# Transformer layer: mixed embeddings, eight-head attention, layer norms, top-1 expert feed-forward

A Trainium2 kernel in raw Bass, and a series of changes to it. Each change is traced through the code, then its result is given.

Eight batches of 512 tokens pass through a software pipeline whose bodies run from i = -2 to B; i = 1 to 5 is a hardware loop and the rest is unrolled. In each body of 32 steps, Tensor computes scores, transposed scores, context and the projections of neighbouring batches, Vector drains PSUM and computes norms and routing, and Scalar applies Exp, Ln and Gelu. Pool gathers embedding rows and, in `mix`, combines expert outputs into `res`, while sync copies between SBUF buffers by DMA and stores `res` to `out`. Semaphores with cumulative counts per batch order everything; `filled` and `emptied` hand the two shared PSUM banks from one use to the next through `claim`.

## The inputs

The reference program's inputs, by name, type and shape:

~~~text
x: int32 [8, 512]
L0_tok_E0: float32 [25000, 75]
L0_tok_E1: float32 [25000, 75]
L0_tok_W0: float32 [75, 64]
L0_tok_b0: float32 [64]
L0_tok_W1: float32 [75, 64]
L0_tok_b1: float32 [64]
L0_tok_Wa: float32 [64, 1]
L0_tok_ba: float32 [1]
L0_attn_Q: float32 [8, 32, 64]
L0_attn_K: float32 [8, 32, 64]
L0_attn_VO: float32 [8, 64, 64]
L0_ffn_W1: float32 [64, 256]
L0_ffn_b1: float32 [256]
L0_ffn_Wg: float32 [256, 8]
L0_ffn_bg: float32 [8]
L0_ffn_Wd: float32 [8, 256, 64]
L0_ffn_bd: float32 [8, 64]
~~~

## The kernel

This version passes the check below.

~~~python
from contextlib import ExitStack
import numpy as np
import concourse.bass as bass
from concourse import mybir
FP32 = mybir.dt.float32
FP32R = mybir.dt.float32r
INT32 = mybir.dt.int32
ALU = mybir.AluOpType
ACT = mybir.ActivationFunctionType
AX = mybir.AxisListType
B, T, C = 8, 512, 64
VOCAB, EMB = 25000, 75
H, R = 8, 32
HID, NE = 256, 8
P = 128
J = T // P
HG = P // R
G = H // HG
M = HID // P
NT = H * J
GT = HG * J
LEAD = NT - 8
S_BANKS, ST_BANKS, P_BUFS = 3, 2, 4
EPS = 1e-5
SHARED = [("ctx_t", -1), ("q1", 1), ("k1", 1), ("x2_t", -1), ("hid0", -1), ("hid1", -1), ("row1", 0), ("gate", -1),
          ("y0", -1), ("y1", -1), ("y2", -1), ("y3", -1), ("v1a", 1), ("v1b", 1),
          ("e0_t", 2), ("e1_t", 2), ("proj", 2), ("proj_t", 2), ("row0", 1), ("x_t", 2),
          ("q0", 2), ("k0", 2), ("v0a", 2), ("v0b", 2)]
POS = {name: n for n, (name, _) in enumerate(SHARED)}
LINKS = {"alpha": 9, "ln1": 7, "ln2": 7, "h1": 1, "row": 4, "gate": 7}
def real(b):
    return not isinstance(b, int) or 0 <= b < B
def at_least(eng, sem, value):
    if not isinstance(value, int) or value > 0:
        eng.wait_ge(sem, value)
def lm_tower(nc, tokens, emb, W0, b0, W1, b1, Wa, ba, QT, KT, VOT, fW1, fb1, Wg, bg, WdT, bd, out):
    ctx = ExitStack()
    with ctx:
        def sb(name, shape, dt=FP32):
            return ctx.enter_context(nc.sbuf_tensor(name, shape, dt))
        def pb(name):
            return ctx.enter_context(nc.psum_tensor(name, [P, 512], FP32))
        def sem(name):
            return ctx.enter_context(nc.semaphore(name))
        ident = sb("ident", [P, P])
        emb_w = sb("emb_w", [EMB, 2, C])
        emb_b = sb("emb_b", [P, 1])
        wa = sb("wa", [P, C])
        ba_s = sb("ba_s", [P, 1])
        w_raw = sb("w_raw", [P, 256 + 256 + 512 + 256])
        w_hi = sb("w_hi", [P, 1280], FP32R)
        w_lo = sb("w_lo", [P, 1280], FP32R)
        QO, KO, VO_, FO = 0, 256, 512, 1024
        fb1_s = sb("fb1_s", [P, M])
        wg = sb("wg", [P, M, NE])
        bg_s = sb("bg_s", [P, NE])
        wd = sb("wd", [P, M, NE * C])
        bd_s = sb("bd_s", [P, NE * C])
        rank = sb("rank", [P, NE])
        half = sb("half", [P, J])
        idx = sb("idx", [P, J], INT32)
        rows = sb("rows", [P, J, 2 * EMB])
        rows_t = sb("rows_t", [EMB, 2, T])
        proj = sb("proj", [P, T])
        lw = sb("lw", [P, J * 2, C])
        logit = sb("logit", [P, J, 2])
        lmax = sb("lmax", [P, J])
        alpha = sb("alpha", [P, J, 2])
        lsum = sb("lsum", [P, J])
        h_now = sb("h_now", [P, J, C])
        h_all = sb("h_all", [P, B, J * C])
        mean = [sb(f"mean{n}", [P, J]) for n in range(2)]
        cent = [sb(f"cent{n}", [P, J, C]) for n in range(2)]
        sq = [sb(f"sq{n}", [P, J, C]) for n in range(2)]
        var = [sb(f"var{n}", [P, J]) for n in range(2)]
        rstd = [sb(f"rstd{n}", [P, J]) for n in range(2)]
        xs = [sb(f"xs{n}", [P, J, 2 * C], FP32R) for n in range(2)]
        xt = [sb(f"xt{n}", [P, T], FP32R) for n in range(2)]
        raw_q = [sb(f"raw_q{g}", [P, 2, T], FP32R) for g in range(G)]
        raw_k = [sb(f"raw_k{g}", [P, 2, T], FP32R) for g in range(G)]
        raw_v = [sb(f"raw_v{g}", [P, J, HG * C]) for g in range(G)]
        full_q = sb("full_q", [P, T])
        qst = sb("qst", [3 * R + 2, H, T], FP32R)
        kst = sb("kst", [3 * R + 2, H, T], FP32R)
        val = sb("val", [P, H, J, C])
        neg_max = sb("neg_max", [P, NT])
        den = sb("den", [P, NT])
        ln_den = sb("ln_den", [P, NT])
        shift = sb("shift", [P, J, HG])
        shift_s = sb("shift_s", [P, J, 2, HG], FP32R)
        shift_t = sb("shift_t", [2 * HG, T], FP32R)
        prob = sb("prob", [P, P_BUFS, T])
        ctx_s = sb("ctx_s", [P, T])
        h1 = sb("h1", [P, J, C])
        hid = sb("hid", [P, M, T])
        gl = sb("gl", [P, J, NE])
        gmax = sb("gmax", [P, J])
        gd = sb("gd", [P, J, NE])
        ge = sb("ge", [P, J, NE])
        gsum = sb("gsum", [P, J])
        gp = sb("gp", [P, J])
        geq = sb("geq", [P, J, NE])
        gtop = sb("gtop", [P, J])
        coef = sb("coef", [P, J, NE])
        yb = sb("yb", [P, 2, NE, C])
        yc = sb("yc", [P, NE, C])
        res = sb("res", [P, J, C])
        s_ps = [pb(f"s_ps{n}") for n in range(S_BANKS)]
        st_ps = [pb(f"st_ps{n}") for n in range(ST_BANKS)]
        ctx_ps = pb("ctx_ps")
        sh_ps = [pb(f"sh_ps{n}") for n in range(2)]
        def bank(name):
            return sh_ps[POS[name] % 2]
        w_loaded, w_split, const_ready = sem("w_loaded"), sem("w_split"), sem("const_ready")
        idx_loaded, rows_loaded, rows_free = sem("idx_loaded"), sem("rows_loaded"), sem("rows_free")
        filled = {name: sem(f"filled_{name}") for name, _ in SHARED}
        emptied = {name: sem(f"emptied_{name}") for name, _ in SHARED}
        alpha_in, alpha_exp = sem("alpha_in"), sem("alpha_exp")
        var_ready = [sem(f"var_ready{n}") for n in range(2)]
        rstd_ready = [sem(f"rstd_ready{n}") for n in range(2)]
        xs_ready = [sem(f"xs_ready{n}") for n in range(2)]
        stacked = [sem(f"stacked{h}") for h in range(H)]
        v_stored = [sem(f"v_stored{h}") for h in range(H)]
        s_done, max_done, s_exp = sem("s_done"), sem("max_done"), sem("s_exp")
        ln_done, shift_ready = sem("ln_done"), sem("shift_ready")
        shift_stored = [sem(f"shift_stored{g}") for g in range(G)]
        st_done, p_done, pv_done = sem("st_done"), sem("p_done"), sem("pv_done")
        ctx_read = sem("ctx_read")
        gate_in, gate_exp, coef_ready = sem("gate_in"), sem("gate_exp"), sem("coef_ready")
        y_used, res_ready, out_stored = sem("y_used"), sem("res_ready"), sem("out_stored")
        pool_step = sem("pool_step")
        pool_turn, sync_turn = sem("pool_turn"), sem("sync_turn")
        link_sem = {name: sem(f"link_{name}") for name in LINKS}
        STACK = 6 * 16
        N_W = 12 * 16 + 16 * 4
        block = ctx.enter_context(nc.Block())
        def s_tile(i, t):
            return (i, t + LEAD) if t < NT - LEAD else (i + 1, t + LEAD - NT)
        def lagged(i, t):
            return s_tile(i, t - 1) if t else (i, LEAD - 1)
        def wait_sync(sp, sema, value):
            at_least(sp, sema, value)
            if not isinstance(value, int):
                sp.sem_inc(sync_turn, 1)
        def load_idx(sp, b):
            wait_sync(sp, rows_loaded, 16 * J * b)
            sp.dma_start(idx[:, :], tokens[b, :].rearrange("(p j) -> p j", j=J)).then_inc(idx_loaded, 16)
        def stack_head(sp, b, h):
            g, r = h // HG, (h % HG) * R
            wait_sync(sp, emptied[f"q{g}"], b + 1)
            wait_sync(sp, emptied[f"k{g}"], b + 1)
            wait_sync(sp, st_done, NT * (b - 1) + J * (h + 1))
            for dst, src, slot, part in ((qst, raw_q, 0, 0), (qst, raw_q, 1, 0), (qst, raw_q, 2, 1),
                                         (kst, raw_k, 0, 0), (kst, raw_k, 1, 1), (kst, raw_k, 2, 0)):
                sp.dma_start(dst[slot * R:(slot + 1) * R, h, :].bitcast(FP32), src[g][r:r + R, part, :].bitcast(FP32)).then_inc(stacked[h], 16)
        def store_v(sp, b, h):
            g = h // HG
            wait_sync(sp, emptied[f"v{g}a"], b + 1)
            wait_sync(sp, emptied[f"v{g}b"], b + 1)
            wait_sync(sp, pv_done, NT // 2 * (b - 1) + J // 2 * (h + 1))
            c0 = (h % HG) * C
            sp.dma_start(val[:, h, :, :], raw_v[g][:, :, c0:c0 + C]).then_inc(v_stored[h], 16)
        def store_shift(sp, b, g):
            wait_sync(sp, emptied[f"row{g}"], b + 1)
            for part in range(2):
                sp.dma_start(qst[3 * R + part:3 * R + part + 1, g * HG:(g + 1) * HG, :].bitcast(FP32),
                             shift_t[part * HG:(part + 1) * HG, :].bitcast(FP32)).then_inc(shift_stored[g], 16)
        def store_out(sp, b):
            wait_sync(sp, res_ready, J * (b + 1))
            sp.dma_start(out[b, :, :].rearrange("(p j) c -> p (j c)", j=J), res[:, :, :].rearrange("p j c -> p (j c)")).then_inc(out_stored, 16)
        def sync_body(sp, i):
            for t in range(NT):
                if t == 2 and real(i):
                    store_v(sp, i, H - 1)
                if t % J == J - 1 and real(i + 1):
                    stack_head(sp, i + 1, t // J)
                if t % J == 2 and t >= 6 and real(i + 1):
                    store_v(sp, i + 1, t // J - 1)
                if t == 12 and real(i):
                    store_shift(sp, i, 1)
                if t == 0 and real(i + 2):
                    load_idx(sp, i + 2)
                if t == 21 and real(i - 1):
                    store_out(sp, i - 1)
                if t == 28 and real(i + 1):
                    store_shift(sp, i + 1, 0)
        @block.sync
        def _(sp):
            for half_ in range(2):
                p = slice(half_ * C, (half_ + 1) * C)
                for off, src in ((QO, QT), (KO, KT), (VO_, VOT), (FO, fW1)):
                    sp.dma_start(w_raw[p, off:off + src.shape[1]], src).then_inc(w_loaded, 16)
            sp.dma_start(emb_w[:, 0, :], W0).then_inc(w_loaded, 16)
            sp.dma_start(emb_w[:, 1, :], W1).then_inc(w_loaded, 16)
            sp.dma_start(emb_b[0:C, :], b0).then_inc(w_loaded, 16)
            sp.dma_start(emb_b[C:P, :], b1).then_inc(w_loaded, 16)
            sp.dma_start(wa[:, :], Wa.to_broadcast([P, C])).then_inc(w_loaded, 16)
            sp.dma_start(ba_s[:, :], ba.to_broadcast([P, 1])).then_inc(w_loaded, 16)
            sp.dma_start(fb1_s[:, :], fb1).then_inc(w_loaded, 16)
            sp.dma_start(wg[:, :, :], Wg.rearrange("(m p) e -> p m e", p=P)).then_inc(w_loaded, 16)
            sp.dma_start(bg_s[:, :], bg.to_broadcast([P, NE])).then_inc(w_loaded, 16)
            sp.dma_start(wd[:, :, :], WdT.rearrange("(m p) f -> p m f", p=P)).then_inc(w_loaded, 16)
            sp.dma_start(bd_s[:, :], bd.to_broadcast([P, NE * C])).then_inc(w_loaded, 16)
            for i in (-2, -1, 0):
                sync_body(sp, i)
            with sp.Fori(1, B - 2) as i:
                sync_body(sp, i)
            for i in (B - 2, B - 1, B):
                sync_body(sp, i)
            sp.wait_ge(out_stored, 16 * B)
        W_ALL = 16 * (8 + 11)
        def gather(pool, b):
            at_least(pool, idx_loaded, 16 * (b + 1))
            at_least(pool, filled["e1_t"], b)
            pool.sem_inc(pool_turn, 1)
            for j in range(J):
                nc.gpsimd.indirect_dma_start(out=rows[:, j, :], out_offset=None, in_=emb,
                                             in_offset=bass.IndirectOffsetOnAxis(ap=idx[:, j:j + 1], axis=0)
                                             ).then_inc(rows_loaded, 16)
        def inverse_std(pool, b, n):
            at_least(pool, var_ready[n], b + 1)
            nc.gpsimd.tensor_tensor(rstd[n][:, :], var[n][:, :], half[:, :], ALU.pow).then_inc(rstd_ready[n], 1)
        def mix(pool, b, j):
            at_least(pool, emptied[f"y{j}"], b + 1)
            at_least(pool, coef_ready, b + 1)
            k = 4 * (J * b + j)
            at_least(pool, res_ready, J * b + j)
            nc.gpsimd.tensor_tensor(yc[:, :, :], yb[:, j % 2, :, :], coef[:, j, :].unsqueeze(2).to_broadcast([P, NE, C]),
                                    ALU.mult).then_inc(pool_step, 1)
            pool.wait_ge(pool_step, k + 1)
            nc.gpsimd.tensor_tensor(yc[:, 0:4, :], yc[:, 0:4, :], yc[:, 4:8, :], ALU.add).then_inc(pool_step, 1)
            pool.wait_ge(pool_step, k + 2)
            nc.gpsimd.tensor_tensor(yc[:, 0:2, :], yc[:, 0:2, :], yc[:, 2:4, :], ALU.add).then_inc(pool_step, 1)
            pool.wait_ge(pool_step, k + 3)
            nc.gpsimd.tensor_tensor(yc[:, 0, :], yc[:, 0, :], yc[:, 1, :], ALU.add).then_inc(pool_step, 1)
            pool.wait_ge(pool_step, k + 4)
            at_least(pool, out_stored, 16 * b)
            nc.gpsimd.tensor_tensor(res[:, j, :], yc[:, 0, :], h1[:, j, :], ALU.add).then_inc(res_ready, 1)
        def pool_body(pool, i):
            if real(i + 2):
                gather(pool, i + 2)
            if real(i - 1):
                inverse_std(pool, i - 1, 1)
                for j in range(J):
                    mix(pool, i - 1, j)
            if real(i + 2):
                inverse_std(pool, i + 2, 0)
        @block.gpsimd
        def _(pool):
            nc.gpsimd.memset(ident[:, :], 0.0).then_inc(const_ready, 1)
            pool.wait_ge(const_ready, 1)
            nc.gpsimd.affine_select(out=ident[:, :], in_=ident[:, :], compare_op=ALU.not_equal, fill=1.0, base=0,
                                    pattern=[[-1, P]], channel_multiplier=1).then_inc(const_ready, 1)
            nc.gpsimd.iota(rank[:, :], pattern=[[-1, NE]], base=NE, channel_multiplier=0,
                           allow_small_or_imprecise_dtypes=True).then_inc(const_ready, 1)
            nc.gpsimd.memset(half[:, :], -0.5).then_inc(const_ready, 1)
            pool.wait_ge(const_ready, 4)
            nc.gpsimd.memset(kst[3 * R:3 * R + 2, :, :].bitcast(FP32), 1.0).then_inc(const_ready, 1)
            pool.wait_ge(const_ready, 5)
            for i in (-2, -1, 0):
                pool_body(pool, i)
            with pool.Fori(1, B - 2) as i:
                pool_body(pool, i)
            for i in (B - 2, B - 1, B):
                pool_body(pool, i)
        def exp_scores(act, b, n):
            at_least(act, max_done, NT * b + n + 1)
            ps = s_ps[n % S_BANKS]
            nc.scalar.activation(ps[:, :], ps[:, :], ACT.Exp, bias=neg_max[:, n:n + 1], scale=-1.0,
                                 accum_out=den[:, n:n + 1]).then_inc(s_exp, 1)
        def exp_probs(act, b, n):
            at_least(act, st_done, NT * b + n + 1)
            at_least(act, pv_done, NT // 2 * b + n // 2 - 1)
            nc.scalar.activation(prob[:, n % P_BUFS, :], st_ps[n % ST_BANKS][:, :], ACT.Exp, scale=-1.0).then_inc(p_done, 1)
        def log_sum(act, b, g):
            at_least(act, s_exp, NT * b + GT * (g + 1))
            nc.scalar.activation(ln_den[:, GT * g:GT * (g + 1)], den[:, GT * g:GT * (g + 1)], ACT.Ln).then_inc(ln_done, 1)
        def alpha_weights(act, b):
            at_least(act, alpha_in, b + 1)
            nc.scalar.activation(alpha[:, :, :], logit[:, :, :], ACT.Exp).then_inc(alpha_exp, 1)
        def gate_weights(act, b):
            at_least(act, gate_in, b + 1)
            nc.scalar.activation(ge[:, :, :], gd[:, :, :], ACT.Exp).then_inc(gate_exp, 1)
        def gelu(act, b, m):
            at_least(act, filled[f"hid{m}"], b + 1)
            nc.scalar.activation(hid[:, m, :], bank(f"hid{m}")[:, :], ACT.Gelu, bias=fb1_s[:, m:m + 1]).then_inc(emptied[f"hid{m}"], 1)
        def act_body(act, i):
            for t in range(NT):
                b, n = lagged(i, t)
                if real(b):
                    exp_scores(act, b, n)
                if real(i):
                    exp_probs(act, i, t)
                if t == 9 and real(i):
                    log_sum(act, i, 1)
                if t == 10 and real(i - 1):
                    for m in range(M):
                        gelu(act, i - 1, m)
                if t == 13 and real(i - 1):
                    gate_weights(act, i - 1)
                if t == 24 and real(i + 2):
                    alpha_weights(act, i + 2)
                if t == 25 and real(i + 1):
                    log_sum(act, i + 1, 0)
        @block.scalar
        def _(act):
            act.wait_ge(w_loaded, W_ALL)
            for i in (-2, -1, 0):
                act_body(act, i)
            with act.Fori(1, B - 2) as i:
                act_body(act, i)
            for i in (B - 2, B - 1, B):
                act_body(act, i)
        def links(dve, name, b):
            count = [0]
            def link(ins):
                count[0] += 1
                ins.then_inc(link_sem[name], 1)
                dve.wait_ge(link_sem[name], LINKS[name] * b + count[0])
                assert count[0] <= LINKS[name]
            return link
        V = nc.vector
        def wide(small, n):
            return small.unsqueeze(2).to_broadcast([P, J, n])
        def row_max(dve, b, n):
            at_least(dve, s_done, NT * b + n + 1)
            V.tensor_reduce(neg_max[:, n:n + 1], s_ps[n % S_BANKS][:, :], AX.X, ALU.min).then_inc(max_done, 1)
        def rows_out(dve, b):
            for n in range(2):
                at_least(dve, filled[f"e{n}_t"], b + 1)
                V.tensor_copy(rows_t[:, n, :], bank(f"e{n}_t")[0:EMB, :]).then_inc(emptied[f"e{n}_t"], 1)
        def proj_out(dve, b):
            at_least(dve, filled["proj"], b + 1)
            V.tensor_scalar(proj[:, :], bank("proj")[:, :], emb_b[:, 0:1], None, ALU.add).then_inc(emptied["proj"], 1)
        def mix_embeddings(dve, b):
            link = links(dve, "alpha", b)
            at_least(dve, filled["proj_t"], b + 1)
            ps = bank("proj_t")[:, :].rearrange("p (k c) -> p k c", c=C)
            lflat = logit[:, :, :].rearrange("p j n -> p (j n)")
            link(V.tensor_tensor(lw[:, :, :], ps, wa[:, :].unsqueeze(1).to_broadcast([P, 2 * J, C]), ALU.mult))
            link(V.tensor_reduce(lflat, lw[:, :, :], AX.X, ALU.add))
            link(V.tensor_scalar(lflat, lflat, ba_s[:, 0:1], None, ALU.add))
            link(V.tensor_reduce(lmax[:, :], logit[:, :, :], AX.X, ALU.max))
            V.tensor_tensor(logit[:, :, :], logit[:, :, :], wide(lmax[:, :], 2), ALU.subtract).then_inc(alpha_in, 1)
            at_least(dve, alpha_exp, b + 1)
            link(V.tensor_reduce(lsum[:, :], alpha[:, :, :], AX.X, ALU.add))
            link(V.reciprocal(lsum[:, :], lsum[:, :]))
            link(V.tensor_tensor(alpha[:, :, :], alpha[:, :, :], wide(lsum[:, :], 2), ALU.mult))
            aflat = alpha[:, :, :].rearrange("p j n -> p (j n)").unsqueeze(2).to_broadcast([P, 2 * J, C])
            V.tensor_tensor(lw[:, :, :], ps, aflat, ALU.mult).then_inc(emptied["proj_t"], 1)
            at_least(dve, emptied["proj_t"], b + 1)
            w4 = lw[:, :, :].rearrange("p (j n) c -> p j n c", n=2)
            h_b = h_all[:, b, :].rearrange("p (j c) -> p j c", c=C)
            link(V.tensor_tensor(h_b, w4[:, :, 0, :], w4[:, :, 1, :], ALU.add))
            link(V.tensor_tensor(h_now[:, :, :], w4[:, :, 0, :], w4[:, :, 1, :], ALU.add))
            layer_norm(dve, b, 0, h_now[:, :, :])
        def layer_norm(dve, b, n, x):
            link = links(dve, f"ln{n + 1}", b)
            link(V.tensor_reduce(mean[n][:, :], x, AX.X, ALU.add))
            link(V.tensor_scalar(mean[n][:, :], mean[n][:, :], 1.0 / C, None, ALU.mult))
            link(V.tensor_tensor(cent[n][:, :, :], x, wide(mean[n][:, :], C), ALU.subtract))
            link(V.tensor_tensor(sq[n][:, :, :], cent[n][:, :, :], cent[n][:, :, :], ALU.mult))
            link(V.tensor_reduce(var[n][:, :], sq[n][:, :, :], AX.X, ALU.add))
            V.tensor_scalar(var[n][:, :], var[n][:, :], 1.0 / C, EPS, ALU.mult, ALU.add).then_inc(var_ready[n], 1)
            at_least(dve, rstd_ready[n], b + 1)
            link(V.tensor_tensor(sq[n][:, :, :], cent[n][:, :, :], wide(rstd[n][:, :], C), ALU.mult))
            link(V.tensor_copy(xs[n][:, :, 0:C], sq[n][:, :, :]))
            V.tensor_tensor(xs[n][:, :, C:2 * C], sq[n][:, :, :], xs[n][:, :, 0:C].bitcast(FP32), ALU.subtract).then_inc(xs_ready[n], 1)
        def x_out(dve, b, n):
            name = ("x_t", "x2_t")[n]
            at_least(dve, filled[name], b + 1)
            V.tensor_copy(xt[n][:, :], bank(name)[:, :]).then_inc(emptied[name], 1)
        def split_qk(dve, b, g, which):
            name = f"{which}{g}"
            raw, scale = (raw_q, -1.0 / C ** 0.5) if which == "q" else (raw_k, 1.0)
            at_least(dve, filled[name], b + 1)
            if which == "q":
                for h in range(g * HG, (g + 1) * HG):
                    at_least(dve, stacked[h], STACK * b)
            ps = bank(name)[:, :]
            V.tensor_scalar(raw[g][:, 0, :], ps, scale, None, ALU.mult).then_inc(emptied[name + "_hi"], 1)
            dve.wait_ge(emptied[name + "_hi"], b + 1)
            V.scalar_tensor_tensor(raw[g][:, 1, :], ps, scale, raw[g][:, 0, :].bitcast(FP32), ALU.mult, ALU.subtract).then_inc(emptied[name], 1)
        for which in "qk":
            for g in range(G):
                emptied[f"{which}{g}_hi"] = sem(f"high_{which}{g}")
        def v_out(dve, b, g, part):
            name = f"v{g}" + "ab"[part]
            at_least(dve, filled[name], b + 1)
            if part == 0:
                for h in range(g * HG, (g + 1) * HG):
                    at_least(dve, v_stored[h], 16 * b)
            V.tensor_copy(raw_v[g][:, 2 * part:2 * part + 2, :].rearrange("p j c -> p (j c)"), bank(name)[:, :]).then_inc(emptied[name], 1)
        def shift_parts(dve, b, g):
            at_least(dve, ln_done, G * b + g + 1)
            cols = slice(GT * g, GT * (g + 1))
            ld = ln_den[:, cols].rearrange("p (h j) -> p j h", j=J)
            nm = neg_max[:, cols].rearrange("p (h j) -> p j h", j=J)
            V.tensor_tensor(shift[:, :, :], ld, nm, ALU.subtract).then_inc(link_sem["row"], 1)
            dve.wait_ge(link_sem["row"], 4 * b + 2 * g + 1)
            V.tensor_copy(shift_s[:, :, 0, :], shift[:, :, :]).then_inc(link_sem["row"], 1)
            dve.wait_ge(link_sem["row"], 4 * b + 2 * g + 2)
            V.tensor_tensor(shift_s[:, :, 1, :], shift[:, :, :], shift_s[:, :, 0, :].bitcast(FP32), ALU.subtract).then_inc(shift_ready, 1)
        def shift_out(dve, b, g):
            at_least(dve, filled[f"row{g}"], b + 1)
            if g == 0:
                at_least(dve, shift_stored[1], 32 * b)
            else:
                at_least(dve, shift_stored[0], 32 * (b + 1))
            V.tensor_copy(shift_t[:, :], bank(f"row{g}")[0:2 * HG, :]).then_inc(emptied[f"row{g}"], 1)
        def ctx_out(dve, b):
            at_least(dve, pv_done, NT // 2 * (b + 1))
            V.tensor_copy(ctx_s[:, :], ctx_ps[:, :]).then_inc(ctx_read, 1)
        def add_attention(dve, b):
            link = links(dve, "h1", b)
            at_least(dve, filled["ctx_t"], b + 1)
            ps = bank("ctx_t")[:, :].rearrange("p (j c) -> p j c", j=J)
            h_b = h_all[:, b, :].rearrange("p (j c) -> p j c", c=C)
            at_least(dve, res_ready, J * b)
            link(V.tensor_tensor(h1[:, :, :], ps[:, :, 0:C], h_b, ALU.add))
            V.tensor_tensor(h1[:, :, :], ps[:, :, C:2 * C], h1[:, :, :], ALU.add).then_inc(emptied["ctx_t"], 1)
            at_least(dve, emptied["ctx_t"], b + 1)
            layer_norm(dve, b, 1, h1[:, :, :])
        def route(dve, b):
            link = links(dve, "gate", b)
            at_least(dve, filled["gate"], b + 1)
            ps = bank("gate")[:, 0:J * NE].rearrange("p (j e) -> p j e", e=NE)
            V.tensor_tensor(gl[:, :, :], ps, bg_s[:, :].unsqueeze(1).to_broadcast([P, J, NE]), ALU.add).then_inc(emptied["gate"], 1)
            at_least(dve, emptied["gate"], b + 1)
            link(V.tensor_reduce(gmax[:, :], gl[:, :, :], AX.X, ALU.max))
            V.tensor_tensor(gd[:, :, :], gl[:, :, :], wide(gmax[:, :], NE), ALU.subtract).then_inc(gate_in, 1)
            at_least(dve, gate_in, b + 1)
            link(V.tensor_scalar(geq[:, :, :], gd[:, :, :], 0.0, None, ALU.is_ge))
            link(V.tensor_tensor(geq[:, :, :], geq[:, :, :], rank[:, :].unsqueeze(1).to_broadcast([P, J, NE]), ALU.mult))
            link(V.tensor_reduce(gtop[:, :], geq[:, :, :], AX.X, ALU.max))
            link(V.tensor_tensor(geq[:, :, :], geq[:, :, :], wide(gtop[:, :], NE), ALU.is_equal))
            at_least(dve, gate_exp, b + 1)
            link(V.tensor_reduce(gsum[:, :], ge[:, :, :], AX.X, ALU.add))
            link(V.reciprocal(gp[:, :], gsum[:, :]))
            V.tensor_tensor(coef[:, :, :], geq[:, :, :], wide(gp[:, :], NE), ALU.mult).then_inc(coef_ready, 1)
        def y_out(dve, b, j):
            at_least(dve, filled[f"y{j}"], b + 1)
            if j >= 2:
                at_least(dve, res_ready, J * b + j - 1)
            V.tensor_tensor(yb[:, j % 2, :, :].rearrange("p e c -> p (e c)"), bank(f"y{j}")[:, :], bd_s[:, :], ALU.add).then_inc(emptied[f"y{j}"], 1)
        def vector_body(dve, i):
            for t in range(NT):
                b, n = s_tile(i, t)
                if real(b):
                    row_max(dve, b, n)
                if real(i - 1):
                    if t == 1:
                        ctx_out(dve, i - 1)
                    if t == 4:
                        add_attention(dve, i - 1)
                    if t == 8:
                        x_out(dve, i - 1, 1)
                    if t == 12:
                        route(dve, i - 1)
                    if 13 <= t < 13 + J:
                        y_out(dve, i - 1, t - 13)
                if real(i):
                    if t == 10:
                        shift_parts(dve, i, 1)
                    if t == 11:
                        shift_out(dve, i, 1)
                if real(i + 1):
                    if t == 6:
                        split_qk(dve, i + 1, 1, "q")
                    if t == 7:
                        split_qk(dve, i + 1, 1, "k")
                    if t in (17, 18):
                        v_out(dve, i + 1, 1, t - 17)
                    if t == 26:
                        shift_parts(dve, i + 1, 0)
                    if t == 27:
                        shift_out(dve, i + 1, 0)
                if real(i + 2):
                    if t == 20:
                        rows_out(dve, i + 2)
                    if t == 22:
                        proj_out(dve, i + 2)
                    if t == 24:
                        mix_embeddings(dve, i + 2)
                    if t == 28:
                        x_out(dve, i + 2, 0)
                    if t == 29:
                        split_qk(dve, i + 2, 0, "q")
                    if t == 30:
                        split_qk(dve, i + 2, 0, "k")
                    if t == 31:
                        v_out(dve, i + 2, 0, 0)
                        v_out(dve, i + 2, 0, 1)
        @block.vector
        def _(dve):
            dve.wait_ge(w_loaded, W_ALL)
            V.tensor_copy(w_hi[:, :], w_raw[:, :]).then_inc(w_split, 1)
            dve.wait_ge(w_split, 1)
            V.tensor_tensor(w_lo[:, :], w_raw[:, :], w_hi[:, :].bitcast(FP32), ALU.subtract).then_inc(w_split, 1)
            dve.wait_ge(const_ready, 5)
            for i in (-2, -1, 0):
                vector_body(dve, i)
            with dve.Fori(1, B - 2) as i:
                vector_body(dve, i)
            for i in (B - 2, B - 1, B):
                vector_body(dve, i)
        PE = nc.tensor
        def claim(pe, i, name):
            at = POS[name] - 2
            body = i
            for _ in range(3 * len(SHARED)):
                if at < 0:
                    at += len(SHARED)
                    body = body - 1
                prev, rel = SHARED[at]
                if isinstance(body + rel, int) and body + rel < 0 and body < -3:
                    return
                if real(body + rel):
                    at_least(pe, emptied[prev], body + rel + 1)
                    return
                at -= 2
        def scores(pe, b, n):
            h, c = divmod(n, J)
            if c == 0:
                pe.wait_ge(stacked[h], STACK * (b + 1))
            if n < S_BANKS:
                last = max(m for m in range(NT) if m % S_BANKS == n)
                at_least(pe, s_exp, NT * (b - 1) + last + 1)
            else:
                at_least(pe, s_exp, NT * b + n - S_BANKS + 1)
            PE.matmul(s_ps[n % S_BANKS][:, :], qst[0:3 * R, h, c * P:(c + 1) * P], kst[0:3 * R, h, :],
                      start=True, stop=True).then_inc(s_done, 1)
        def scores_t(pe, b, n):
            h, c = divmod(n, J)
            if n % GT == 0:
                pe.wait_ge(shift_stored[n // GT], 32 * (b + 1))
            at_least(pe, p_done, NT * b + n - ST_BANKS + 1)
            PE.matmul(st_ps[n % ST_BANKS][:, :], kst[:, h, c * P:(c + 1) * P], qst[:, h, :],
                      start=True, stop=True).then_inc(st_done, 1)
        def context(pe, b, pair):
            h, c = divmod(2 * pair, J)
            if c == 0:
                pe.wait_ge(v_stored[h], 16 * (b + 1))
            if pair == 0:
                at_least(pe, ctx_read, b)
            pe.wait_ge(p_done, NT * b + 2 * pair + 2)
            for d in range(2):
                last = PE.matmul(ctx_ps[d * C:(d + 1) * C, :], val[:, h, c + d, :], prob[:, (2 * pair + d) % P_BUFS, :],
                                 start=(pair == 0), stop=(pair == NT // 2 - 1))
            last.then_inc(pv_done, 1)
        def transposes(pe, i, name, pieces, rows_):
            claim(pe, i, name)
            for j, piece in enumerate(pieces):
                last = PE.transpose(bank(name)[0:rows_, j * P:(j + 1) * P], piece, ident[:, :])
            last.then_inc(filled[name], 1)
        def embed_t(pe, i, b):
            at_least(pe, rows_loaded, 16 * J * (b + 1))
            for n in range(2):
                transposes(pe, i, f"e{n}_t", [rows[:, j, n * EMB:(n + 1) * EMB] for j in range(J)], EMB)
        def embed_proj(pe, i, b):
            claim(pe, i, "proj")
            for n in range(2):
                at_least(pe, emptied[f"e{n}_t"], b + 1)
                last = PE.matmul(bank("proj")[n * C:(n + 1) * C, :], emb_w[:, n, :], rows_t[:, n, :], start=True, stop=True)
            last.then_inc(filled["proj"], 1)
        def two_pass(out_ap, parts, moving, off=None):
            PE.matmul(out_ap, parts[0], moving, start=True, stop=False)
            return PE.matmul(out_ap, parts[1], moving, start=False, stop=True)
        def project_qk(pe, i, b, g, which):
            name = f"{which}{g}"
            claim(pe, i, name)
            at_least(pe, emptied["x_t"], b + 1)
            o = (QO if which == "q" else KO) + g * P
            two_pass(bank(name)[:, :], (w_hi[:, o:o + P], w_lo[:, o:o + P]), xt[0][:, :]).then_inc(filled[name], 1)
        def project_v(pe, i, b, g, part):
            name = f"v{g}" + "ab"[part]
            claim(pe, i, name)
            at_least(pe, emptied["x_t"], b + 1)
            o = VO_ + g * HG * C
            for d in range(2):
                tok = slice((2 * part + d) * P, (2 * part + d + 1) * P)
                dst = bank(name)[:, d * HG * C:(d + 1) * HG * C]
                PE.matmul(dst, xt[0][:, tok], w_hi[:, o:o + HG * C], start=True, stop=False)
                last = PE.matmul(dst, xt[0][:, tok], w_lo[:, o:o + HG * C], start=False, stop=True)
            last.then_inc(filled[name], 1)
        def shift_row(pe, i, b, g):
            at_least(pe, shift_ready, G * b + g + 1)
            transposes(pe, i, f"row{g}", [shift_s[:, j, :, :].bitcast(FP32).rearrange("p a h -> p (a h)") for j in range(J)], 2 * HG)
        def hidden(pe, i, b, m):
            name = f"hid{m}"
            claim(pe, i, name)
            at_least(pe, emptied["x2_t"], b + 1)
            o = FO + m * P
            two_pass(bank(name)[:, :], (w_hi[:, o:o + P], w_lo[:, o:o + P]), xt[1][:, :]).then_inc(filled[name], 1)
        def gate(pe, i, b):
            claim(pe, i, "gate")
            for m in range(M):
                at_least(pe, emptied[f"hid{m}"], b + 1)
            for j in range(J):
                for m in range(M):
                    last = PE.matmul(bank("gate")[:, j * NE:(j + 1) * NE], hid[:, m, j * P:(j + 1) * P], wg[:, m, :],
                                     start=(m == 0), stop=(m == M - 1))
            last.then_inc(filled["gate"], 1)
        def experts(pe, i, b, j):
            name = f"y{j}"
            claim(pe, i, name)
            for m in range(M):
                last = PE.matmul(bank(name)[:, :], hid[:, m, j * P:(j + 1) * P], wd[:, m, :], start=(m == 0), stop=(m == M - 1))
            last.then_inc(filled[name], 1)
        def tensor_body(pe, i):
            for t in range(NT):
                b, n = s_tile(i, t)
                if real(b):
                    scores(pe, b, n)
                if real(i):
                    scores_t(pe, i, t)
                if t == 0 and real(i - 1):
                    context(pe, i - 1, NT // 2 - 1)
                if t % 2 == 0 and t >= 2 and real(i):
                    context(pe, i, t // 2 - 1)
                if real(i - 1):
                    if t == 3:
                        at_least(pe, ctx_read, i)
                        transposes(pe, i, "ctx_t", [ctx_s[:, j * P:(j + 1) * P] for j in range(J)], P)
                    if t == 7:
                        at_least(pe, xs_ready[1], i)
                        transposes(pe, i, "x2_t", [xs[1][:, j, :].bitcast(FP32) for j in range(J)], P)
                    if t in (8, 9):
                        hidden(pe, i, i - 1, t - 8)
                    if t == 11:
                        gate(pe, i, i - 1)
                    if 12 <= t < 12 + J:
                        experts(pe, i, i - 1, t - 12)
                if real(i) and t == 10:
                    shift_row(pe, i, i, 1)
                if real(i + 1):
                    if t == 5:
                        project_qk(pe, i, i + 1, 1, "q")
                    if t == 6:
                        project_qk(pe, i, i + 1, 1, "k")
                    if t in (16, 17):
                        project_v(pe, i, i + 1, 1, t - 16)
                    if t == 26:
                        shift_row(pe, i, i + 1, 0)
                if real(i + 2):
                    if t == 19:
                        embed_t(pe, i, i + 2)
                    if t == 21:
                        embed_proj(pe, i, i + 2)
                    if t == 23:
                        at_least(pe, emptied["proj"], i + 3)
                        transposes(pe, i, "proj_t", [proj[:, j * P:(j + 1) * P] for j in range(J)], P)
                    if t == 27:
                        at_least(pe, xs_ready[0], i + 3)
                        transposes(pe, i, "x_t", [xs[0][:, j, :].bitcast(FP32) for j in range(J)], P)
                    if t == 28:
                        project_qk(pe, i, i + 2, 0, "q")
                    if t == 29:
                        project_qk(pe, i, i + 2, 0, "k")
                    if t in (30, 31):
                        project_v(pe, i, i + 2, 0, t - 30)
        @block.tensor
        def _(pe):
            pe.wait_ge(const_ready, 5)
            pe.wait_ge(w_split, 2)
            for i in (-2, -1, 0):
                tensor_body(pe, i)
            with pe.Fori(1, B - 2) as i:
                tensor_body(pe, i)
            for i in (B - 2, B - 1, B):
                tensor_body(pe, i)
def kernel(x, L0_tok_E0, L0_tok_E1, L0_tok_W0, L0_tok_b0, L0_tok_W1, L0_tok_b1, L0_tok_Wa, L0_tok_ba,
           L0_attn_Q, L0_attn_K, L0_attn_VO, L0_ffn_W1, L0_ffn_b1, L0_ffn_Wg, L0_ffn_bg, L0_ffn_Wd, L0_ffn_bd):
    import concourse.bacc as bacc
    from concourse.bass_utils import run_bass_kernel_spmd
    a = np.ascontiguousarray
    arrays = {
        "tokens": a(x),
        "emb": a(np.concatenate([np.asarray(L0_tok_E0), np.asarray(L0_tok_E1)], axis=1)),
        "W0": a(L0_tok_W0), "b0": a(np.asarray(L0_tok_b0).reshape(C, 1)),
        "W1": a(L0_tok_W1), "b1": a(np.asarray(L0_tok_b1).reshape(C, 1)),
        "Wa": a(np.asarray(L0_tok_Wa).reshape(1, C)), "ba": a(np.asarray(L0_tok_ba).reshape(1, 1)),
        "QT": a(np.asarray(L0_attn_Q).reshape(H * R, C).T), "KT": a(np.asarray(L0_attn_K).reshape(H * R, C).T),
        "VOT": a(np.asarray(L0_attn_VO).transpose(1, 0, 2).reshape(C, H * C)),
        "fW1": a(L0_ffn_W1), "fb1": a(np.asarray(L0_ffn_b1).reshape(M, P).T),
        "Wg": a(L0_ffn_Wg), "bg": a(np.asarray(L0_ffn_bg).reshape(1, NE)),
        "WdT": a(np.asarray(L0_ffn_Wd).transpose(1, 0, 2).reshape(HID, NE * C)),
        "bd": a(np.asarray(L0_ffn_bd).reshape(1, NE * C)),
    }
    nc = bacc.Bacc("TRN2", target_bir_lowering=False, num_devices=1)
    aps = {n: nc.dram_tensor(n, v.shape, mybir.dt.from_np(v.dtype), kind="ExternalInput").ap() for n, v in arrays.items()}
    out = nc.dram_tensor("out", (B, T, C), FP32, kind="ExternalOutput").ap()
    lm_tower(nc, out=out, **aps)
    r = run_bass_kernel_spmd(nc, [arrays], core_ids=[0])
    return r.results[0]["out"]
~~~

## The check

Each version is built for the chip and then run in the instruction-level simulator with its race detector on. The run must end, and the outputs must be finite and agree with the reference within bounds. A version can fail by a data race (a PSUM bank conflict among them), a semaphore race, a deadlock, NaN or inf, wrong values, a read of memory that it has not written, or a refusal by the build. The simulator fills memory that was never written with NaN and refuses most reads of bytes that still belong to an earlier tile.

## Change 1, to the kernel above

~~~diff
--- before.py
+++ after.py
@@ -416,7 +416,7 @@
             at_least(dve, filled["ctx_t"], b + 1)
             ps = bank("ctx_t")[:, :].rearrange("p (j c) -> p j c", j=J)
             h_b = h_all[:, b, :].rearrange("p (j c) -> p j c", c=C)
-            at_least(dve, res_ready, J * b)
+            dve.wait_ge(out_stored, 16 * (b + 1))
             link(V.tensor_tensor(h1[:, :, :], ps[:, :, 0:C], h_b, ALU.add))
             V.tensor_tensor(h1[:, :, :], ps[:, :, C:2 * C], h1[:, :, :], ALU.add).then_inc(emptied["ctx_t"], 1)
             at_least(dve, emptied["ctx_t"], b + 1)
~~~

In `add_attention` the wait on `res_ready` at `J * b` is replaced by a wait on `out_stored` at `16 * (b + 1)`. Two things are to be checked: whether `h1` is rewritten only after `mix` has finished reading it for the previous batch, and whether `out_stored` can reach `16 * (b + 1)` before `add_attention` for batch `b` has run.

The last add of `mix` reads `h1[:, j, :]` and increments `res_ready`. `store_out` for batch b - 1 waits for `res_ready` at 4 * b, so a count of 16 * (b + 1) implies that all earlier reads of `h1` are done. The rewrite of `h1` would be ordered.

`out_stored` starts at 0 and grows by 16 per `store_out`. In body 1, at `t == 4`, `add_attention` for batch 0 asks for 16, the store of batch 0 itself. That store needs `res_ready` at 4, hence `mix` for batch 0, hence `coef_ready` from `route` at `t == 12`, behind the wait on Vector.

The engines close a circle even sooner. Sync reaches that store at `t == 21`, but at `t == 7` `stack_head(sp, 2, 1)` needs `st_done` at 32 + 8 = 40. Tensor has finished 32 + 7 = 39 and stands at `t == 6`, where `claim` for `k1` needs `emptied["ctx_t"]` at 1. That increment belongs to the second `tensor_tensor` of `add_attention`, behind Vector's wait. All three are deadlocked.

Verdict: it deadlocks.

Result: the version deadlocked.

~~~text
DeadlockException: Deadlock detected!
simulate(): machine quiescent with 8 timeline(s) still parked — deadlock:
  Core 0: DVE waits for SP, SP waits for PE, PE waits for DVE.
  The program has branches, so an instruction said to be still to come may never run.
  Core 0: DVE is stuck at I-4362 (FusedRegOps, just before kernel.py:420): out_stored (Sem194) is 0 and must be >= 16. SP I-426 (DMACopy, kernel.py:170) would add 16, but comes 58 instructions after I-338, where SP is stuck; 3 more instructions would add to it.
  Core 0: SP is stuck at I-338 (EventSemaphore, just before kernel.py:155): st_done (Sem185) is 39 and must be >= 40. PE I-3381 (Matmult, kernel.py:538) adds 1 on each pass of its loop, and PE is stuck in that loop at I-3467; 95 more instructions would add to it.
[cut]
~~~

## Change 2, to the kernel above

~~~diff
--- before.py
+++ after.py
@@ -186,6 +186,7 @@
                     store_shift(sp, i + 1, 0)
         @block.sync
         def _(sp):
+            sp.sem_inc(out_stored, 16)
             for half_ in range(2):
                 p = slice(half_ * C, (half_ + 1) * C)
                 for off, src in ((QO, QT), (KO, KT), (VO_, VOT), (FO, fW1)):
@@ -224,7 +225,8 @@
             at_least(pool, emptied[f"y{j}"], b + 1)
             at_least(pool, coef_ready, b + 1)
             k = 4 * (J * b + j)
-            at_least(pool, res_ready, J * b + j)
+            if j:
+                at_least(pool, res_ready, J * b + j)
             nc.gpsimd.tensor_tensor(yc[:, :, :], yb[:, j % 2, :, :], coef[:, j, :].unsqueeze(2).to_broadcast([P, NE, C]),
                                     ALU.mult).then_inc(pool_step, 1)
             pool.wait_ge(pool_step, k + 1)
@@ -234,7 +236,6 @@
             pool.wait_ge(pool_step, k + 3)
             nc.gpsimd.tensor_tensor(yc[:, 0, :], yc[:, 0, :], yc[:, 1, :], ALU.add).then_inc(pool_step, 1)
             pool.wait_ge(pool_step, k + 4)
-            at_least(pool, out_stored, 16 * b)
             nc.gpsimd.tensor_tensor(res[:, j, :], yc[:, 0, :], h1[:, j, :], ALU.add).then_inc(res_ready, 1)
         def pool_body(pool, i):
             if real(i + 2):
@@ -304,6 +305,7 @@
                     log_sum(act, i + 1, 0)
         @block.scalar
         def _(act):
+            act.preload_act_table_set("natural_log_exp_and_others")
             act.wait_ge(w_loaded, W_ALL)
             for i in (-2, -1, 0):
                 act_body(act, i)
@@ -416,7 +418,7 @@
             at_least(dve, filled["ctx_t"], b + 1)
             ps = bank("ctx_t")[:, :].rearrange("p (j c) -> p j c", j=J)
             h_b = h_all[:, b, :].rearrange("p (j c) -> p j c", c=C)
-            at_least(dve, res_ready, J * b)
+            dve.wait_ge(out_stored, 16 * (b + 1))
             link(V.tensor_tensor(h1[:, :, :], ps[:, :, 0:C], h_b, ALU.add))
             V.tensor_tensor(h1[:, :, :], ps[:, :, C:2 * C], h1[:, :, :], ALU.add).then_inc(emptied["ctx_t"], 1)
             at_least(dve, emptied["ctx_t"], b + 1)
~~~

`out_stored` starts 16 higher, `add_attention` waits on it at `16 * (b + 1)`, `mix` loses its own `out_stored` wait and its first `res_ready` wait, and an activation table set is preloaded. Two things are to be checked: whether the path from `add_attention` through `coef_ready` orders the writes of `res` and `yc`, and whether `sp.wait_ge(out_stored, 16 * B)` covers the last store.

`add_attention` for batch b waits for 16 * (b + 1). With 16 given at the head of sync, that means b landed stores, batches 0 to b - 1; batch 0 passes at once. The store of batch b - 1 waited for `res_ready` at 4 * b, so every add of that batch had read `yc`. On Vector, `route` at `t == 12` follows `add_attention` at `t == 4` and raises `coef_ready` to b + 1, which each `mix` call awaits before its first multiply. The writes of `res` and the first write of `yc` are thus ordered; for j from 1 to 3 the wait on `res_ready` at `J * b + j` remains. The preloaded set holds exp and ln and moves no semaphore.

The eight stores bring `out_stored` to 16 + 8 * 16 = 144. The count is already 128 after the store of batch 6. The waits on it are `16 * (b + 1)` in `add_attention`, at most 128, and `sp.wait_ge(out_stored, 16 * B)`, again 128. The step from 128 to 144 is awaited by neither, so the program can end with the last store in flight: a semaphore race.

Verdict: it fails with a semaphore race.

Result: the version failed with a semaphore race.

~~~text
SemaphoreRace: The program ends on core 0 but no engine of the core is ordered after these semaphore increments. Wait for each on core 0 before the program ends (a plain Pool drain also waits for Pool's own DMAs):
  semaphore $194 out_stored: SP (I-625) (incremented it to 144)
~~~

## Change 3, to the kernel above

~~~diff
--- before.py
+++ after.py
@@ -224,7 +224,6 @@
             at_least(pool, emptied[f"y{j}"], b + 1)
             at_least(pool, coef_ready, b + 1)
             k = 4 * (J * b + j)
-            at_least(pool, res_ready, J * b + j)
             nc.gpsimd.tensor_tensor(yc[:, :, :], yb[:, j % 2, :, :], coef[:, j, :].unsqueeze(2).to_broadcast([P, NE, C]),
                                     ALU.mult).then_inc(pool_step, 1)
             pool.wait_ge(pool_step, k + 1)
~~~

The wait on `res_ready` at `J * b + j` is removed from the start of `mix`. Two things are to be checked: whether the first multiply into `yc` is ordered after the preceding `mix` call's final add has read `yc[:, 0, :]`, and whether `y_out` refills `yb[:, j % 2]` only after the `mix` call that reads that half is done.

A `mix` call waits for `pool_step` at k + 4 before its final add, which reads `yc[:, 0, :]` and signals `res_ready`, not `pool_step`. The next call's first multiply writes all of `yc` after waits on `emptied[f"y{j}"]` and `coef_ready`. For j = 1 of batch 0, `emptied["y1"]` comes from a `y_out` that waits on `filled["y1"]` alone, and `coef_ready` was raised before either call. Pool has therefore waited through the fourth step of call 0 but not for its final add, and the multiply of call 1 races with that read of `yc`.

The Trainium skill's page on GPSIMD has each Q7 core finish its share of one instruction before starting the next. Both instructions keep each core on its own 16 partitions, so it is the race detector's completion rule that breaks here, and by that page the read precedes the write on a chip.

For `yb`, `y_out` with j of 2 or 3 waits for `res_ready` at `J * b + j - 1`, the completion of call j - 2. For j of 0 or 1, `add_attention` has already waited for `J * b`. That place holds.

Verdict: it fails with a data race.

Result: the version failed with a data race.

~~~text
RaceCondition: Single-core race (core 0)
WRITE(yc) without proper synchronization with prior op READ(yc) which is Pool instruction #35, but this WRITE is only synchronized with Pool instructions through #34.
Prior Instruction I-743 :  PL TensorTensor wait:S[out_stored]>=R[Pool_tmp_740] out=[dt.float32@res_set:[[256, 128], [1, 64]]] in=[dt.float32@yc_set:[[512, 128], [1, 64]], dt.float32@h1_set:[[256, 128], [1, 64]]] op=AluOpType.add  update:S[res_ready]++1
Current Instruction I-746 :  PL TensorTensor wait:S[coef_ready]>=R[Pool_Pool___fori_688_i_snap_691] out=[dt.float32@yc_set:[[512, 128], [1, 512]]] in=[dt.float32@yb_set+512:[[1024, 128], [1, 512]], dt.float32@coef_set+8:[[32, 128], [1, 8], [0, 64]]] op=AluOpType.mult  update:S[pool_step]++1
~~~

## Change 4, to the kernel above

~~~diff
--- before.py
+++ after.py
@@ -207,7 +207,7 @@
                 sync_body(sp, i)
             for i in (B - 2, B - 1, B):
                 sync_body(sp, i)
-            sp.wait_ge(out_stored, 16 * B)
+            sp.wait_ge(out_stored, 16 * (B + 1))
         W_ALL = 16 * (8 + 11)
         def gather(pool, b):
             at_least(pool, idx_loaded, 16 * (b + 1))
@@ -224,7 +224,8 @@
             at_least(pool, emptied[f"y{j}"], b + 1)
             at_least(pool, coef_ready, b + 1)
             k = 4 * (J * b + j)
-            at_least(pool, res_ready, J * b + j)
+            if j:
+                at_least(pool, res_ready, J * b + j)
             nc.gpsimd.tensor_tensor(yc[:, :, :], yb[:, j % 2, :, :], coef[:, j, :].unsqueeze(2).to_broadcast([P, NE, C]),
                                     ALU.mult).then_inc(pool_step, 1)
             pool.wait_ge(pool_step, k + 1)
@@ -234,7 +235,6 @@
             pool.wait_ge(pool_step, k + 3)
             nc.gpsimd.tensor_tensor(yc[:, 0, :], yc[:, 0, :], yc[:, 1, :], ALU.add).then_inc(pool_step, 1)
             pool.wait_ge(pool_step, k + 4)
-            at_least(pool, out_stored, 16 * b)
             nc.gpsimd.tensor_tensor(res[:, j, :], yc[:, 0, :], h1[:, j, :], ALU.add).then_inc(res_ready, 1)
         def pool_body(pool, i):
             if real(i + 2):
@@ -304,6 +304,7 @@
                     log_sum(act, i + 1, 0)
         @block.scalar
         def _(act):
+            act.preload_act_table_set("natural_log_exp_and_others")
             act.wait_ge(w_loaded, W_ALL)
             for i in (-2, -1, 0):
                 act_body(act, i)
@@ -416,7 +417,7 @@
             at_least(dve, filled["ctx_t"], b + 1)
             ps = bank("ctx_t")[:, :].rearrange("p (j c) -> p j c", j=J)
             h_b = h_all[:, b, :].rearrange("p (j c) -> p j c", c=C)
-            at_least(dve, res_ready, J * b)
+            dve.wait_ge(out_stored, 16 * (b + 1))
             link(V.tensor_tensor(h1[:, :, :], ps[:, :, 0:C], h_b, ALU.add))
             V.tensor_tensor(h1[:, :, :], ps[:, :, C:2 * C], h1[:, :, :], ALU.add).then_inc(emptied["ctx_t"], 1)
             at_least(dve, emptied["ctx_t"], b + 1)
~~~

`add_attention` now waits on `out_stored` at `16 * (b + 1)`, the closing sync wait rises to `16 * (B + 1)`, `mix` drops its `out_stored` wait and its first `res_ready` wait, and a table set is preloaded. Two things are to be checked: whether the increments of `out_stored` add up to `16 * (B + 1)`, and whether `add_attention` can obtain its count before `store_out` of the same batch.

`store_out` runs for b = 0 to 7 and adds 16 each time, so `out_stored` ends at 128. The closing wait asks for 16 * 9 = 144, which sync could never obtain. That wait stands behind all the bodies, and sync stops long before it.

In body 1, at `t == 4`, `add_attention` for batch 0 asks for 16 while the count is 0. The first source in sync's order is `store_out` for batch 0, which needs four adds of `mix`, which need `coef_ready` from `route` at `t == 12`, later on the waiting Vector queue.

The circle closes through three engines. Vector waits for the store that sync issues at `t == 21` of body 1. Sync is held at `t == 7`, where `stack_head(sp, 2, 1)` needs `st_done` at 32 + 8 = 40. Tensor has supplied 39, through `t == 6`, and there `claim` for `k1` needs `emptied["ctx_t"]` at 1. The second `tensor_tensor` of `add_attention` gives that, behind Vector's wait. The run deadlocks; the table preload and the waits dropped from `mix` supply no count.

Verdict: it deadlocks.

Result: the version deadlocked.

~~~text
DeadlockException: Deadlock detected!
simulate(): machine quiescent with 8 timeline(s) still parked — deadlock:
  Core 0: DVE waits for SP, SP waits for PE, PE waits for DVE.
  The program has branches, so an instruction said to be still to come may never run.
  Core 0: DVE is stuck at I-4340 (FusedRegOps, just before kernel.py:421): out_stored (Sem194) is 0 and must be >= 16. SP I-426 (DMACopy, kernel.py:170) would add 16, but comes 58 instructions after I-338, where SP is stuck; 3 more instructions would add to it.
  Core 0: SP is stuck at I-338 (EventSemaphore, just before kernel.py:155): st_done (Sem185) is 39 and must be >= 40. PE I-3360 (Matmult, kernel.py:539) adds 1 on each pass of its loop, and PE is stuck in that loop at I-3446; 95 more instructions would add to it.
[cut]
~~~

## Change 5, to the kernel above

~~~diff
--- before.py
+++ after.py
@@ -155,9 +155,9 @@
                 sp.dma_start(dst[slot * R:(slot + 1) * R, h, :].bitcast(FP32), src[g][r:r + R, part, :].bitcast(FP32)).then_inc(stacked[h], 16)
         def store_v(sp, b, h):
             g = h // HG
-            wait_sync(sp, emptied[f"v{g}a"], b + 1)
-            wait_sync(sp, emptied[f"v{g}b"], b + 1)
-            wait_sync(sp, pv_done, NT // 2 * (b - 1) + J // 2 * (h + 1))
+            at_least(sp, emptied[f"v{g}a"], b + 1)
+            at_least(sp, emptied[f"v{g}b"], b + 1)
+            at_least(sp, pv_done, NT // 2 * (b - 1) + J // 2 * (h + 1))
             c0 = (h % HG) * C
             sp.dma_start(val[:, h, :, :], raw_v[g][:, :, c0:c0 + C]).then_inc(v_stored[h], 16)
         def store_shift(sp, b, g):
~~~

The three waits in `store_v` become plain `at_least` calls, so no `sync_turn` increment follows any of them. Two things are to be checked: whether all three loop-dependent waits, on `emptied` twice and on `pv_done`, take effect before the `dma_start` into `val[:, h, :, :]`, and whether no engine relies on the `sync_turn` count that these increments supplied.

`store_v` first waits for `emptied[f"v{g}a"]` and `emptied[f"v{g}b"]` at b + 1; each is raised once per batch by a `tensor_copy` of `v_out` into one half of `raw_v[g]`. It then waits for `pv_done` at 16 * (b - 1) + 2 * (h + 1), which counts the pairs of `context` that read head h of the previous batch from `val`. The Trainium skill's DMA page says that waits happen on the issuing sequencer before dispatch. Sync passes the three in turn, so the DMA starts with `raw_v[g]` full and `val[:, h, :, :]` free. Its addresses use `g` and `h`, Python integers, and carry no loop register.

The name `sync_turn` is printed where it is declared and in `sp.sem_inc(sync_turn, 1)` of `wait_sync`; both uses leave it a count that gates nothing. What other engines take from `store_v` is `v_stored[h]`, still 16 per batch. `context` waits for it at `16 * (b + 1)` before reading `val`, and `v_out` at `16 * b` before refilling `raw_v[g]`. Every order therefore stands with its counts unchanged.

Verdict: it passes the check.

Result: the version passed the check.
